# A change to a kernel

A Trainium2 kernel in raw Bass. Each change is traced through the code before it is run; then its result is given, and at the end why.

## The inputs

From the reference program:

~~~python
kernel_name = 'mk_gnn_resnorm_d2_gnn_r8_2656a6'
~~~

The reference program's inputs, by name, type and shape:

~~~text
x: float32 [12500, 32]
src: int32 [200000]
dst: int32 [200000]
edge_attr_3: float32 [200000, 3]
edge_weight: float32 [200000]
L1_gnn_w1: float32 [1, 64]
L1_gnn_b1: float32 [64]
L1_gnn_w2: float32 [64, 384]
L1_gnn_b2: float32 [384]
~~~

## The kernel

This version passes the check below. Parts that the changes do not touch are left out, as marked.

~~~python
import math
from contextlib import ExitStack
import concourse.bass as bass
from concourse import mybir
F32 = mybir.dt.float32
BF16 = mybir.dt.bfloat16
I32 = mybir.dt.int32
ALU = mybir.AluOpType
ACT = mybir.ActivationFunctionType
AX = mybir.AxisListType
P = 128
E = 200000
N = 12500
D = 32
MUL = 8
H = 64
RD = 6 * MUL * MUL
T = 16
COLS = 1568
CR = 1564
BATCHES = COLS // T
PAIRS = BATCHES // 2
NPP = 98
SG = 3
SIZES = (3, 3, 3, 3, 2, 2)
GROUPS = len(SIZES)
FIRST = [sum(SIZES[:g]) for g in range(GROUPS)]
BEYOND = (-4, -3, -1, 0, 1, 3, 4, 5, 5, 6, 6, 8, 8, 9, 11, 11)
NC = 7
CHUNKS = NPP // NC
SPANS = 7
DEEP = 7
FOUND = (3, 4)
FETCHED = tuple(T - n for n in FOUND)
FOUND_PAIR = sum(FOUND)
FETCHED_PAIR = sum(FETCHED)
ALL_FOUND = FOUND_PAIR * (PAIRS - 1)
WHOLE = (T, CR - (BATCHES - 1) * T)
GT = max(FOUND)
AHEAD = 5
BL = 7
LN = NPP // BL
SPAN = COLS // SPANS
SPAN_PAIRS = PAIRS // SPANS
SENTINEL = P * NPP
EPS = 1e-5
SPARE = P * NPP + 1
RC = 92
LAST = P - 1
E_REST = E - LAST * CR
TL = CR - (BATCHES - 1) * T
GROUPS_L = FIRST.index(TL)
N_REST = N - LAST * NPP
C_SS = 0.25
C_SV = 0.25
C_VS = math.sqrt(3.0) / (4.0 * math.sqrt(2.0))
C_A0 = 0.25 / math.sqrt(2.0)
C_A1 = math.sqrt(3.0) / 8.0
C_A2 = 3.0 / 8.0
STEPS = {"layer0": 8, "layer1": 16}
class Steps:
    def __init__(self, eng, sem, base=0):
        self.eng, self.sem, self.base, self.n = eng, sem, base, 0
    def mark(self, ins):
        ins.then_inc(self.sem, 1)
        self.n += 1
    def settle(self):
        self.eng.wait_ge(self.sem, self.base + self.n)
def build_program(nc, x, src, dst, edge_attr, edge_weight, w1, b1, w2, b2, out):
    with ExitStack() as ctx:
        def sb(name, shape, dt=F32):
            return ctx.enter_context(nc.sbuf_tensor(name, shape, dt))
        def sem(name):
            return ctx.enter_context(nc.semaphore(name))
        def pair(name):
            return [sem(f"{name}_{k}") for k in range(2)]
        def dram(name, shape):
            return nc.dram_tensor(name, shape, F32, kind="Internal").ap()
# ... lines 79 to 84 left out
        sorted_d = dram("sorted_d", (P * CR, 6))
        src_all = sb("src_all", [P, COLS + 2 * DEEP * T], I32)
        dst_i = sb("dst_i", [P, COLS], I32)
        dst_f = sb("dst_f", [P, COLS])
        rest_f = sb("rest_f", [P, COLS])
        same = sb("same", [P, COLS])
        unit = sb("unit", [P, COLS, 3])
        inv_len = sb("inv_len", [P, COLS])
        w_sb = sb("w_sb", [P, COLS])
        x_room = sb("x_room", [P, T * D * MUL])
        x_sb = x_room[:, 0:NPP * D].rearrange("p (j f) -> p j f", f=D)
        x1_sb = sb("x1_sb", [P, NPP, D])
# ... lines 97 to 189 left out
        ps_r = ctx.enter_context(nc.psum_tensor("ps_r", [P, 2, 3, 512], F32))
        ps_m = ctx.enter_context(nc.psum_tensor("ps_m", [P, 2, 512], F32))
# ... lines 192 to 202 left out
        loaded_attr = sem("loaded_attr")
# ... lines 204 to 209 left out
        dve_step = sem("dve_step")
        u_step = sem("u_step")
        next_loaded = sem("next_loaded")
        lensq_ready = sem("lensq_ready")
        len_ready = sem("len_ready")
# ... lines 215 to 234 left out
        frame_ready = sem("frame_ready")
        frame_stored = sem("frame_stored")
# ... lines 237 to 289 left out
        def unsorted(eng):
            eng.wait_ge(flag_ready, 1)
            return eng.value_load(flag[0:1, 0:1], min_val=0, max_val=E) > 0
        def spread(ap, axis, n):
            a = ap.unsqueeze(axis)
            shape = list(a.shape)
            shape[axis] = n
            return a.to_broadcast(shape)
        def load_nodes_or_edges(eng, tile, flat, per, done):
            full = flat[0:LAST * per].rearrange("(p t) -> p t", t=per)
            eng.dma_start(tile[0:112, 0:per], full[0:112, :]).then_inc(done, 16)
            eng.dma_start(tile[112:LAST, 0:per], full[112:LAST, :]).then_inc(done, 16)
            rest = flat.shape[0] - LAST * per
            eng.dma_start(tile[LAST:P, 0:rest], flat[LAST * per:].unsqueeze(0)).then_inc(done, 16)
        frame_rows = frame_d
        run_rows = [r.rearrange("(p t) f -> p (t f)", p=P) for r in (run1_d, run2_d)]
        x1_rows = x1_d.rearrange("(p j) f -> p (j f)", p=P)
        @block.sync
        def _(sp):
# ... lines 309 to 322 left out
            load_nodes_or_edges(sp, unit[:, :, :].rearrange("p t c -> p (t c)"),
                                edge_attr.rearrange("e c -> (e c)"), 3 * CR, loaded_attr)
            sp.dma_start(w2_sb[0:H, :], w2).then_inc(loaded_net, 16)
            sp.dma_start(w2_sb[H:H + 1, :], b2.unsqueeze(0)).then_inc(loaded_net, 16)
            sp.dma_start(w1_col[:, :], w1.rearrange("a h -> h a")).then_inc(loaded_net, 16)
            sp.dma_start(b1_col[:, :], b1.unsqueeze(1)).then_inc(loaded_net, 16)
            with sp.If(unsorted(sp)):
                sp.wait_ge(u_start, 2)
                sp.dma_start(start_d[0:P * NPP, :].rearrange("(p j) a -> p (j a)", p=P), upto[:, :]
# ... lines 332 to 334 left out
                sp.dma_start(heads6[0:LAST, :], sorted_d.rearrange("(p t) c -> p (t c)", p=P)[1:P, 0:6]
                             ).then_inc(u_heads, 16)
                with sp.Fori(0, CR // RC) as c:
                    sp.wait_ge(u_chunk_free, c + 1)
                    sp.dma_start(chunk6.rearrange("p t c -> p (t c)"),
                                 sorted_d.rearrange("(p t) c -> p (t c)", p=P)[:, bass.ds(c * (RC * 6), RC * 6)]
                                 ).then_inc(u_chunk, 16)
            for c in range((COLS + P - 1) // P):
                w = min(P, COLS - c * P)
                sp.wait_ge(w_copied, c + 1)
                sp.dma_start(weight_t[c * P:c * P + w, :], wt_out[c % 2][0:w, :]).then_inc(w_stored[c % 2], 16)
            def store_frames(n):
                sp.wait_ge(frame_ready, n + 1)
                sp.dma_start(frame_rows[:, n * SPAN * 9:(n + 1) * SPAN * 9],
                             frame_s.rearrange("p t c a -> p (t c a)")).then_inc(frame_stored, 16)
            def layer0(i):
                for k in range(2):
                    b = 2 * i + k
                    sp.wait_ge(runs_turned, b + 1)
                    n = TL if isinstance(i, int) and b == BATCHES - 1 else T
                    sp.dma_start(run_rows[0][:, bass.ds(b * (T * D), n * D)],
                                 runs_t[k][:, 0:n, :].rearrange("p t f -> p (t f)")
                                 ).then_inc(runs_stored[k], 16)
            for n in range(SPANS):
                store_frames(n)
                with sp.Fori(n * SPAN_PAIRS, min((n + 1) * SPAN_PAIRS, PAIRS - 1)) as i:
                    layer0(i)
            layer0(PAIRS - 1)
            def nodes0(i):
                for k in range(2):
                    c = 2 * i + k
                    sp.wait_ge(nout_ready[0], c + 1)
                    sp.dma_start(x1_rows[:, bass.ds(c * (NC * D), NC * D)],
                                 nout[k][:, :, :].rearrange("p j f -> p (j f)")
                                 ).then_inc(nout_stored[0][k], 16)
            with sp.Fori(0, CHUNKS // 2) as i:
                nodes0(i)
            def back_frame(b, k):
                if not isinstance(b, int) or b > 1:
                    sp.wait_ge(back_ready, b - 1)
                sp.dma_start(frame_b[k][:, :, :, :].rearrange("p t c a -> p (t c a)"),
                             frame_rows[:, bass.ds(b * (T * 9), T * 9)]).then_inc(frame_b_loaded[k], 16)
            def store_runs2(b, k):
                sp.wait_ge(runs_turned, BATCHES + b + 1)
                n = TL if isinstance(b, int) and b == BATCHES - 1 else T
                sp.dma_start(run_rows[1][:, bass.ds(b * (T * D), n * D)],
                             runs_t[k][:, 0:n, :].rearrange("p t f -> p (t f)")).then_inc(runs_stored[k], 16)
            def layer1(i):
                for k in range(2):
                    b = 2 * i + k
                    if not isinstance(b, int) or b > 1:
                        sp.wait_ge(radial_ready, T * (b - 1))
                        sp.wait_ge(rotated_in, b - 1)
                    else:
                        sp.wait_ge(ngot_used[0], CHUNKS)
                        sp.wait_ge(w_stored[0], 16 * 7)
                        sp.wait_ge(w_stored[1], 16 * 6)
                        sp.wait_ge(frame_stored, 16 * SPANS)
                    sp.dma_start(hid[k][0:H, :],
                                 weight_t[bass.ds(b * T, T), :].rearrange("t p -> (t p)").partition_broadcast(H)
                                 ).then_inc(hid_loaded[k], 16)
                    sp.dma_start(frame[k][:, :, :, :].rearrange("p t c a -> p (t c a)"),
                                 frame_rows[:, bass.ds(b * (T * 9), T * 9)]).then_inc(frame_loaded[k], 16)
                    if not isinstance(b, int) or b > 0:
                        back_frame(b - 1, 1 - k)
# ... lines 400 to 409 left out
            def nodes1(i):
                for k in range(2):
                    c = 2 * i + k
                    sp.wait_ge(nout_ready[1], c + 1)
                    for lo, hi in ((0, 112), (112, LAST)):
                        sp.dma_start(out_rows[lo:hi, bass.ds(c * (NC * D), NC * D)],
                                     nout[k][lo:hi, :, :].rearrange("p j f -> p (j f)")
                                     ).then_inc(nout_stored[1][k], 16)
# ... lines 418 to 425 left out
        def _(pool):
# ... lines 427 to 429 left out
            pool.affine_select(out=ident[:, :], in_=ident[:, :], compare_op=ALU.not_equal, fill=1.0,
                               base=0, pattern=[[-1, P]], channel_multiplier=1).then_inc(consts_made, 1)
            pool.iota(node_i[:, :], pattern=[[1, NPP]], base=0, channel_multiplier=NPP).then_inc(consts_made, 1)
            pool.memset(before_p[:, :], 1.0).then_inc(pool_step, 1)
            pool.wait_ge(pool_step, 2)
            pool.affine_select(out=before_p[:, :], in_=before_p[:, :], compare_op=ALU.is_gt, fill=0.0,
                               base=0, pattern=[[1, P]], channel_multiplier=-1).then_inc(consts_made, 1)
            pool.iota(first_i[:, :], pattern=[[NPP, P]], base=0, channel_multiplier=0).then_inc(consts_made, 1)
            pool.iota(block_row_i[:, :], pattern=[[P, BL]], base=0, channel_multiplier=1).then_inc(consts_made, 1)
            pool.iota(spare_i[:, :], pattern=[[0, 1]], base=SPARE, channel_multiplier=1).then_inc(consts_made, 1)
            pool.wait_ge(consts_made, 6)
            pool.memset(unit[96:P, E_REST:COLS, :], 1.0).then_inc(other_pads_set, 1)
            pool.wait_ge(other_pads_set, 1)
            pool.memset(unit[0:96, CR:COLS, :], 1.0).then_inc(other_pads_set, 1)
            pool.wait_ge(other_pads_set, 2)
            pool.memset(w2_sb[H:P, :], 0.0).then_inc(other_pads_set, 1)
            with pool.If(unsorted(pool)):
# ... lines 447 to 459 left out
                pool.wait_ge(first_resorted, 1)
            def layer0(i, first, last=False):
                for q in range(2):
                    if not first:
                        pool.wait_ge(idx_deep_ready, 2 * (i - 1) + q + 1)
                    for k in range(DEEP):
                        if not (first and q == 0):
                            pool.wait_ge(terms1_ready, DEEP * (2 * i + q - 1) + k + 1)
                            pool.wait_ge(got1_landed[k], 16 * (FETCHED_PAIR * i + q * FETCHED[k % 2]))
                        pool.sem_inc(pool_go, 1)
                        pair, odd = DEEP * i + (DEEP * q + k) // 2, (DEEP * q + k) % 2
                        found_earlier = FOUND_PAIR * (pair - AHEAD // 2) - (0 if odd else FOUND[1])
                        whole = last and q == 1 and k >= DEEP - 2
                        for t in range(WHOLE[odd] if whole else FETCHED[odd]):
                            if t < FETCHED[odd] and not (first and DEEP * q + k < AHEAD):
                                pool.wait_ge(found_steps, (BL - 1) * found_earlier
                                             + (t + 1) * (BL - 1) * FOUND[1 - odd] // FETCHED[odd])
                                pool.sem_inc(pool_go, 1)
                            pool.indirect_dma_start(got_deep[k][:, t, :], None, x,
                                                    bass.IndirectOffsetOnAxis(ap=idx_deep[q][:, k * T + t:k * T + t + 1],
                                                                              axis=0)
                                                    ).then_inc(got1_landed[k], 16)
# ... lines 482 to 485 left out
            def runs_in_dram(layer):
                pool.wait_ge(runs_stored[0], 16 * PAIRS * (layer + 1))
                pool.wait_ge(runs_stored[1], 16 * PAIRS * (layer + 1))
            def nodes_in_dram():
                pool.wait_ge(nout_stored[0][0], 16 * (CHUNKS // 2))
                pool.wait_ge(nout_stored[0][1], 16 * (CHUNKS // 2))
            def nodes(layer, table):
                for c in range(CHUNKS):
                    if c > 2:
                        pool.wait_ge(ngot_used[layer], c - 2)
                        pool.sem_inc(pool_go, 1)
                    for j in range(c * NC, (c + 1) * NC):
                        pool.indirect_dma_start(ngot[c % 2][:, c // 2, j - c * NC, :], None, table,
                                                bass.IndirectOffsetOnAxis(ap=pos[:, j:j + 1], axis=0)
                                                ).then_inc(ngot_landed[c], 16)
# ... lines 501 to 505 left out
            nodes(0, run1_d)
            def layer1(i, rounds, last=False):
                for k in range(2):
                    b = 2 * i + k
# ... lines 510 to 528 left out
            pool.wait_ge(radial_ready, T * (BATCHES - 1) + TL)
            pool.sem_inc(pool_go, 1)
            nodes(1, run2_d)
        @block.scalar
        def _(act):
            for c in range((COLS + P - 1) // P):
                w = min(P, COLS - c * P)
                if c == 4:
                    act.wait_ge(loaded_x, 48)
# ... lines 538 to 543 left out
            def spread_masks(b, k, done):
                act.copy(masks[k][:, :, 1:T],
                         spread(same[:, bass.ds(b * T + 1, T - 1)], 1, D)).then_inc(done, 1)
            def turn_runs(k, done):
                act.copy(runs_t[k][:, :, :], runs[k][:, :, :].rearrange("p f t -> p t f")
                         ).then_inc(done, 1)
            def take_terms(landed, slot, k, n):
                act.wait_ge(got1_landed[slot], landed)
                act.copy(terms0[k][:, :, 0:n], got_deep[slot][:, 0:n, :].rearrange("p t f -> p f t")
                         ).then_inc(terms1_ready, 1)
            def turn0(b, k, pairs_before):
                act.wait_ge(scanned, b + 1)
                if not isinstance(b, int) or pairs_before > 0:
                    act.wait_ge(runs_stored[k], 16 * pairs_before)
                turn_runs(k, runs_turned)
            def layer0(i, first, last=False):
                for j in range(2 * DEEP):
                    b, k, q = 2 * DEEP * i + j, j % 2, j // DEEP
                    if j == (2 if first else 0):
                        if first:
                            turn0(1, 1, 0)
                        act.wait_ge(lensq_ready, i + 1)
                        act.activation(small[:, 0, :], small[:, 0, :], ACT.Sqrt).then_inc(len_ready, 1)
                    if not (first and j < 2):
                        act.wait_ge(scanned, b - 1)
                    spread_masks(b, k, masks1_ready)
                    n = WHOLE[k] if last and j >= 2 * DEEP - 2 else FETCHED[k]
                    take_terms(16 * (FETCHED_PAIR * i + (FETCHED_PAIR if q else FETCHED[k]) + n - FETCHED[k]), j % DEEP, k, n)
                    if not (first and j in (0, 2)):
                        turn0(b - 1, 1 - k, DEEP * i + (j - 1) // 2)
                    if j % DEEP == DEEP - 1:
                        act.copy(idx_deep[q][:, :], src_all[:, bass.ds((2 * i + q + 2) * (DEEP * T), DEEP * T)]
                                 ).then_inc(idx_deep_ready, 1)
            act.wait_ge(same_ready, 1)
            act.wait_ge(w_copied, (COLS + P - 1) // P)
            layer0(0, True)
            with act.Fori(1, SPANS - 1) as i:
                layer0(i, False)
            layer0(SPANS - 1, False, True)
            turn0(BATCHES - 1, 1, PAIRS - 1)
            def nodes(layer):
                with act.Fori(0, CHUNKS // 2) as i:
                    for k in range(2):
                        c = 2 * i + k
                        act.wait_ge(var_ready[layer], c + 1)
                        act.activation(sdev[k][:, :], var[k][:, :], ACT.Sqrt).then_inc(sdev_ready[layer], 1)
            nodes(0)
            def masks2(b, k):
                if not isinstance(b, int) or b > 1:
                    act.wait_ge(scanned, BATCHES + b - 1)
                spread_masks(b, k, masks2_ready)
            def carry_and_turn(b, k):
                act.wait_ge(scanned, BATCHES + b + 1)
                if not isinstance(b, int) or b > 1:
                    act.wait_ge(runs_stored[k], 8 * (2 * PAIRS + b - k))
                else:
                    act.wait_ge(runs_stored[k], 16 * PAIRS)
                turn_runs(k, runs_turned)
            def relu(k, loads):
                act.wait_ge(hid_loaded[k], 16 * loads)
                act.activation(hid[k][0:H, :], hid[k][0:H, :], ACT.Relu, bias=b1_col[:, :],
                               scale=w1_col[:, :]).then_inc(hid_ready, 1)
            def layer1(i, last=False):
                for k in range(2):
                    b = 2 * i + k
# ... lines 609 to 612 left out
                    if not isinstance(b, int) or b > 1:
                        act.wait_ge(multiplied, GROUPS * (b - 1))
                    act.copy(f_along[k][:, 0:n, :, 0, :], spread(got[k][:, 0:n, 0:MUL], 2, 2)).then_inc(f0_copied, 1)
                    act.copy(idx[k][:, :], src_all[:, bass.ds((b + 2) * T, T)]).then_inc(idx_ready, 1)
                    act.wait_ge(rotated_in, b + 1)
                    act.copy(f_across[k][:, 0:n, 1, 0, :], f_across[k][:, 0:n, 0, 1, :]).then_inc(turned_copied, 1)
# ... lines 619 to 636 left out
        def _(pe):
            pe.wait_ge(worse_ready, 1)
            pe.matmul(ps_m[0:1, 0, 0:1], worse[:, :], ones[:, 0:1], start=True, stop=True).then_inc(worse_summed, 1)
            pe.wait_ge(loaded_w, 48)
            pe.wait_ge(consts_made, 6)
            with pe.If(unsorted(pe)):
                pe.wait_ge(u_hot, 1)
                pe.matmul(ps_r[:, 0, 0, 0:NPP], hot_p[1][:, 0, :], hot_p[1][:, 0, 0:NPP], start=True, stop=False,
                          skip_group_check=True).then_inc(u_hot_free, 1)
                with pe.Fori(0, BATCHES) as b:
                    pe.wait_ge(u_hot, b + 2)
# ... lines 648 to 651 left out
                pe.matmul(ps_r[:, 0, 0, 0:NPP], hot_p[1][:, 0, :], hot_p[1][:, 0, 0:NPP], start=False, stop=True,
                          skip_group_check=True).then_inc(u_hot_free, 1)
                pe.wait_ge(u_local, 1)
                pe.matmul(ps_r[:, 1, 0, 0:1], before_p[:, :], tail[:, 0:1], start=True, stop=True).then_inc(u_base, 1)
                with pe.Fori(0, CR) as t:
                    pe.wait_ge(u_column, t + 1)
# ... lines 658 to 667 left out
            counts = ps_r[:, 0, 0, 0:NPP]
            def count(b, k, first, last):
                pe.wait_ge(hot_ready, b + 1)
                for t in range(T):
                    mm = pe.matmul(counts, hot_p[k][:, t, :], hot_j[k][:, t, :],
                                   start=(first and t == 0), stop=(last and t == T - 1),
                                   skip_group_check=True)
                mm.then_inc(hot_counted, 1)
# ... lines 676 to 686 left out
            def find(i, k):
                b = 2 * i + k
                pe.wait_ge(hot_s_ready, b + 1)
                for g in range(FOUND[k]):
# ... lines 691 to 700 left out
                    mm.then_inc(found_ready, 1)
            def layer0(i, first, last):
                for k in range(2):
                    b = 2 * i + k
                    if not (last and k == 1):
                        spread_codes(i + k, 1 - k)
                    find(i, k)
                    count(b, k, first and k == 0, False)
# ... lines 709 to 718 left out
            pe.matmul(ps_r[:, 1, 0, 0:1], before_p[:, :], upto[:, NPP - 1:NPP], start=True, stop=True
                      ).then_inc(base_ready, 1)
            def nodes(i, layer, first):
                for k in range(2):
                    c = 2 * i + k
                    pe.wait_ge(pick_ready[layer], c + 1)
                    if not first:
                        pe.wait_ge(ngot_used[layer], c - 1)
                    for j in range(NC):
                        mm = pe.matmul(ps_m[:, k, j * D:(j + 1) * D], pick[k][:, j, :], tail[:, :],
                                       start=True, stop=True)
                    mm.then_inc(carry_ready[layer], 1)
# ... lines 731 to 734 left out
            def add_halves(b, k, vs):
                if vs[0] == 0:
                    pe.wait_ge(halves_ready, GROUPS * (b + 1))
                    if not isinstance(b, int) or b > 1:
                        pe.wait_ge(scanned, BATCHES + b - 1)
                for v in vs:
                    mm = pe.matmul(terms2[k].rearrange("p o t -> p t o"), ident[:, :], halves[k][:, v, :, :],
                                   start=(v == 0), stop=(v == MUL - 1))
                if vs[-1] == MUL - 1:
                    mm.then_inc(summed, 1)
            def add_last_halves(lo, hi):
                pe.wait_ge(halves_ready, GROUPS * (BATCHES - 1) + (FIRST + [T]).index(hi))
                for v in range(MUL):
                    mm = pe.matmul(terms2[1].rearrange("p o t -> p t o")[:, lo:hi, :], ident[:, :], halves[1][:, v, lo:hi, :],
                                   start=(v == 0), stop=(v == MUL - 1))
                if hi == TL:
                    mm.then_inc(summed, 1)
            def add_axes(b, k, back=back, n=T):
                pe.wait_ge(back_ready, b + 1)
                for a in range(3):
                    mm = pe.matmul(terms2[k][:, MUL:D, :].rearrange("p (u i) t -> p t i u", i=3)[:, 0:n], ident[:, :],
                                   back[:, a, 0:n], start=(a == 0), stop=(a == 2))
                mm.then_inc(axes_summed, 1)
            def radial(b, k, g):
                if not isinstance(b, int) or b > 0 or g > 1:
                    pe.wait_ge(multiplied, GROUPS * b + g - 1)
                for t in range(SIZES[g]):
                    col = (FIRST[g] + t) * P
                    pe.matmul(ps_r[:, g % 2, t, 0:RD], hid[k][:, col:col + P], wc[:, :], start=True, stop=True
                              ).then_inc(radial_ready, 1)
            def layer1(i, last=False):
                for k in range(2):
                    b = 2 * i + k
# ... lines 768 to 804 left out
        def _(dve):
# ... lines 806 to 815 left out
            def first_indices(done):
                for q in range(2):
                    done(dve.tensor_copy(idx_deep[q][:, :], src_all[:, q * DEEP * T:(q + 1) * DEEP * T]))
                for k in range(2):
                    done(dve.tensor_copy(idx[k][:, :], src_all[:, k * T:(k + 1) * T]))
                done(dve.tensor_copy(src_all[:, COLS:COLS + 2 * DEEP * T], src_all[:, 0:2 * DEEP * T]))
# ... lines 822 to 825 left out
            s.settle()
            dve.tensor_reduce(worse[:, :], rest_f[:, :], AX.X, ALU.add).then_inc(worse_ready, 1)
            dve.wait_ge(loaded_src, 48)
            first_indices(s.mark)
# ... lines 830 to 854 left out
            def make_hot(b, k):
                cut = bass.ds(b * T, T)
                s.mark(dve.tensor_tensor(hot_p[k][:, :, :], spread(iota, 1, T),
                                         spread(dst_p[:, cut], 2, P), ALU.is_equal))
                return dve.tensor_tensor(hot_j[k][:, :, :], spread(iota[:, 0:NPP], 1, T),
                                         spread(dst_j[:, cut], 2, NPP), ALU.is_equal)
            def rounds(n, per, body):
                start = s.base + s.n
                with dve.Fori(0, n) as i:
                    s.base, s.n = start + i * per, 0
                    body(i)
                    assert s.n == per, (body.__name__, s.n)
                s.base, s.n = start + n * per, 0
            def sort_edges():
                dve.wait_ge(loaded_src, 48)
                dve.wait_ge(loaded_attr, 48)
                dve.wait_ge(loaded_w, 48)
                split_dst()
                dve.memset(hot_p[1][:, :, :], 0.0).then_inc(u_hot, 1)
                def count_batch(b):
                    dve.wait_ge(u_hot_free, b + 1)
                    make_hot(b, 0).then_inc(u_hot, 1)
# ... lines 877 to 924 left out
                def take_chunk(c):
                    cut = bass.ds(c * RC, RC)
                    dve.wait_ge(u_chunk, 16 * (c + 1))
                    s.mark(dve.tensor_scalar(src_all[:, cut], chunk6[:, :, 0], 0.0, None, ALU.add))
                    s.mark(dve.tensor_scalar(dst_f[:, cut], chunk6[:, :, 1], 0.0, None, ALU.add))
                    s.mark(dve.tensor_scalar(w_sb[:, cut], chunk6[:, :, 2], 0.0, None, ALU.add))
                    dve.tensor_scalar(unit[:, cut, :], chunk6[:, :, 3:6], 0.0, None, ALU.add
                                      ).then_inc(u_chunk_free, 1)
# ... lines 933 to 955 left out
            def split_src():
# ... lines 957 to 965 left out
                for size, high in ((NPP, r), (LN, a128)):
# ... lines 967 to 977 left out
                    s.settle()
                    dve.tensor_scalar(high, quot, 1.0 if size == NPP else float(P), None, ALU.mult).then_inc(codes_ready, 1)
                dve.tensor_copy(l, node_f).then_inc(codes_ready, 1)
            split_src()
            s.mark(dve.memset(runs[1][:, :, T - 1:T], 0.0))
            for k in range(2):
                s.mark(dve.memset(masks[k][:, :, 0:1], 0.0))
            def make_wc():
                dve.wait_ge(loaded_net, 64)
                blocks = w2_sb[:, 0:3 * MUL * MUL].rearrange("h (q u v) -> h q u v", q=3, u=MUL)
                vec = w2_sb[:, 3 * MUL * MUL:RD].rearrange("h (u v m) -> h u v m", u=MUL, m=3)
                scalars, axis, across = (wc[:, 128 * n:128 * (n + 1)].rearrange("h (v u) -> h u v", u=MUL) for n in range(3))
                a0 = wtmp[:, :].rearrange("h (u v) -> h u v", u=MUL)
                s.mark(dve.tensor_scalar(a0, vec[:, :, :, 0], C_A0, None, ALU.mult))
                s.mark(dve.tensor_scalar(scalars[:, :, 0:MUL], blocks[:, 0], C_SS, None, ALU.mult))
                s.mark(dve.tensor_scalar(scalars[:, :, MUL:2 * MUL], blocks[:, 1], C_SV, None, ALU.mult))
                s.mark(dve.tensor_scalar(axis[:, :, 0:MUL], blocks[:, 2], C_VS, None, ALU.mult))
                s.mark(dve.tensor_scalar(across[:, :, MUL:2 * MUL], vec[:, :, :, 1], -C_A1, None, ALU.mult))
                s.settle()
                s.mark(dve.scalar_tensor_tensor(axis[:, :, MUL:2 * MUL], vec[:, :, :, 2],
                                                C_A2 * 2.0 / 3.0, a0, ALU.mult, ALU.add))
                dve.scalar_tensor_tensor(across[:, :, 0:MUL], vec[:, :, :, 2], -C_A2 / 3.0, a0,
                                         ALU.mult, ALU.add).then_inc(wc_ready, 1)
            def split_x():
                dve.wait_ge(loaded_x, 48)
                dve.wait_ge(parts_ready, 1)
                s.mark(dve.tensor_tensor(left, x_blocks, hi, ALU.subtract))
                s.settle()
                dve.tensor_copy(mid, left).then_inc(parts_ready, 1)
                dve.wait_ge(parts_ready, 2)
                dve.wait_ge(w_copied, (COLS + P - 1) // P)
                dve.tensor_tensor(lo, left, mid, ALU.subtract).then_inc(parts_ready, 1)
            def make_hot_s(i, k):
                b, n = 2 * i + k, FOUND[k]
                if not isinstance(b, int) or b > 1:
                    dve.wait_ge(found_ready, FOUND_PAIR * i - (0 if k else FOUND[1]))
                dve.wait_ge(rows_ready, b + 1)
                dve.tensor_tensor(hot_s[k].rearrange("p g a e -> p a g e"),
                                  spread(rows[:, 0:n * P].rearrange("p (g e) -> p g e", g=n), 1, BL),
                                  block_row[:, :].unsqueeze(2).unsqueeze(3).to_broadcast([P, BL, n, P]),
                                  ALU.is_equal).then_inc(hot_s_ready, 1)
            def select(i, k):
                b, n, found_earlier = 2 * i + k, FOUND[k], FOUND_PAIR * i + k * FOUND[0]
                for g in range(n):
                    dve.wait_ge(found_ready, found_earlier + g + 1)
                    dve.tensor_tensor(chosen[:, g], found[g % 3].rearrange("p (f l) -> p f l", f=D),
                                      spread(hot_l[:, g, :], 1, D), ALU.mult).then_inc(selected, 1)
                dve.wait_ge(selected, found_earlier + n)
                dve.wait_ge(terms1_ready, b + 1)
                s.mark(dve.tensor_reduce(terms0[k][:, :, T - n:T].rearrange("p f g -> p g f"),
                                         chosen[:, 0:n], AX.X, ALU.add))
                s.settle()
            def make_frames(n):
                if n > 0:
                    dve.wait_ge(frame_stored, 16 * n)
                cut = unit[:, n * SPAN:(n + 1) * SPAN, :]
                n0, n1, n2 = (cut[:, :, c] for c in (1, 2, 0))
                f = frame_s
                sign, inv, n0i, n1i, sn0 = (small[:, c, :] for c in range(5))
                length, squares = small[:, 0, :], f[:, :, 0, :]
                s.mark(dve.tensor_tensor(squares, cut, cut, ALU.mult))
                s.settle()
                dve.tensor_reduce(length, squares, AX.X, ALU.add).then_inc(lensq_ready, 1)
                dve.wait_ge(len_ready, n + 1)
                s.mark(dve.reciprocal(length, length))
                s.settle()
                s.mark(dve.tensor_tensor(cut, cut, spread(length, 2, 3), ALU.mult))
                s.settle()
                s.mark(dve.tensor_scalar(sign, n2, 0.0, 2.0, ALU.is_ge, ALU.mult))
                s.settle()
                s.mark(dve.tensor_scalar(sign, sign, -1.0, None, ALU.add))
                s.settle()
                s.mark(dve.tensor_tensor(inv, sign, n2, ALU.add))
                s.mark(dve.tensor_tensor(sn0, sign, n0, ALU.mult))
                s.settle()
                s.mark(dve.reciprocal(inv, inv))
                s.settle()
                s.mark(dve.tensor_tensor(n0i, n0, inv, ALU.mult))
                s.mark(dve.tensor_tensor(n1i, n1, inv, ALU.mult))
                s.settle()
                s.mark(dve.tensor_tensor(inv, sn0, n0i, ALU.mult))
                s.mark(dve.tensor_tensor(f[:, :, 0, 2], n1, n0i, ALU.mult))
                s.mark(dve.tensor_tensor(f[:, :, 1, 2], n1, n1i, ALU.mult))
                s.settle()
                s.mark(dve.scalar_tensor_tensor(f[:, :, 1, 1], f[:, :, 0, 2], -1.0, sign, ALU.mult, ALU.mult))
                s.mark(dve.tensor_scalar(f[:, :, 0, 1], inv, -1.0, 1.0, ALU.mult, ALU.add))
                s.mark(dve.tensor_tensor(f[:, :, 1, 2], sign, f[:, :, 1, 2], ALU.subtract))
                s.settle()
                s.mark(dve.tensor_scalar(f[:, :, 0, 2], f[:, :, 0, 2], -1.0, None, ALU.mult))
                s.mark(dve.tensor_scalar(f[:, :, 2, 1], sn0, -1.0, None, ALU.mult))
                s.mark(dve.tensor_scalar(f[:, :, 2, 2], n1, -1.0, None, ALU.mult))
                s.mark(dve.tensor_copy(f[:, :, 0:2, 0], cut[:, :, 1:3]))
                s.mark(dve.tensor_copy(f[:, :, 2, 0], n2))
                s.settle()
                dve.sem_inc(frame_ready, 1)
            def scan(b, k):
                carry(b, k, terms0[k])
                scan_terms(k, terms0[k])
            def carry(b, k, added):
                s.mark(dve.scalar_tensor_tensor(added[:, :, 0], runs[1 - k][:, :, T - 1], same[:, bass.ds(b * T, 1)],
                                                added[:, :, 0], ALU.mult, ALU.add))
                s.settle()
            def scan_terms(k, added):
                dve.tensor_tensor_scan(runs[k][:, :, :].rearrange("p f t -> p (f t)"),
                                       masks[k][:, :, :].rearrange("p f t -> p (f t)"),
                                       added.rearrange("p f t -> p (f t)"),
                                       0.0, ALU.mult, ALU.add).then_inc(scanned, 1)
            def layer0(i, first, last=False):
                for k in range(2):
                    b = 2 * i + k
                    if not first:
                        dve.wait_ge(hot_counted, b - 1)
                    make_hot(b, k).then_inc(hot_ready, 1)
                    n = FOUND[k]
                    s.mark(dve.tensor_tensor(hot_l[:, 0:n, :], spread(iota[:, 0:LN], 1, n),
                                             spread(code_l[:, bass.ds(i * FOUND_PAIR + k * FOUND[0], n)], 2, LN), ALU.is_equal))
                    if not (last and k == 1):
                        make_hot_s(i + k, 1 - k)
                    s.settle()
                    if not (first and k == 0):
                        dve.wait_ge(scanned, b)
                    select(i, k)
                    dve.wait_ge(masks1_ready, b + 1)
                    if not first:
                        dve.wait_ge(runs_turned, b - 1)
                    scan(b, k)
            def loop(body, count, peeled=1):
                s.base, s.n = s.base + s.n, 0
                for i in range(peeled):
                    body(i, i == 0)
                start = s.base + s.n
                per = STEPS[body.__name__]
                with dve.Fori(peeled, count) as i:
                    s.base, s.n = start + (i - peeled) * per, 0
                    body(i, False)
                    assert s.n == per, (body.__name__, s.n)
                s.base, s.n = start + (count - peeled) * per, 0
            split_x()
            dve.wait_ge(parts_ready, 3)
            dve.wait_ge(codes_ready, 4)
            s.settle()
            make_hot_s(0, 0)
            layer0(0, True)
            make_wc()
            dve.wait_ge(loaded_attr, 48)
            make_frames(0)
            for n in range(SPANS):
                if n > 0:
                    make_frames(n)
                start, first_pair, per = s.base + s.n, max(n * SPAN_PAIRS, 1), STEPS["layer0"]
                end_pair = min((n + 1) * SPAN_PAIRS, PAIRS - 2)
                with dve.Fori(first_pair, end_pair) as i:
                    s.base, s.n = start + (i - first_pair) * per, 0
                    layer0(i, False)
                    assert s.n == per, s.n
                s.base, s.n = start + (end_pair - first_pair) * per, 0
            layer0(PAIRS - 2, False, True)
            def scan_whole(b):
                k = b % 2
                dve.wait_ge(scanned, b)
                dve.wait_ge(terms1_ready, b + 1)
                dve.wait_ge(masks1_ready, b + 1)
                dve.wait_ge(runs_turned, b - 1)
                scan(b, k)
            for b in (BATCHES - 2, BATCHES - 1):
                dve.wait_ge(hot_counted, b - 1)
                make_hot(b, b % 2).then_inc(hot_ready, 1)
            scan_whole(BATCHES - 2)
            dve.wait_ge(hot_counted, BATCHES)
            s.mark(dve.tensor_copy(deg[:, :], ps_r[:, 0, 0, 0:NPP]))
            s.settle()
            dve.tensor_tensor_scan(upto[:, :], ones[:, :], deg[:, :], 0.0, ALU.mult, ALU.add
                                   ).then_inc(local_ready, 1)
            dve.wait_ge(base_ready, 1)
# ... lines 1152 to 1160 left out
            s.mark(dve.tensor_scalar(goes_on[:, :], goes_on[:, :], -1.0, None, ALU.add))
            s.mark(dve.tensor_scalar(goes_on_j[:, :], node[:, :], node[:, 0:1], None, ALU.subtract))
            s.settle()
            s.mark(dve.tensor_scalar(goes_on_j[:, :], goes_on_j[:, :], goes_on[:, 0:1], -1.0, ALU.subtract, ALU.mult))
            s.mark(dve.tensor_scalar(inv_deg[:, :], upto[:, :], -1.0, 0.0, ALU.add, ALU.max))
            s.settle()
            dve.tensor_copy(pos[:, :], inv_deg[:, :]).then_inc(pos_ready, 1)
# ... lines 1168 to 1175 left out
            def nodes(layer):
                weight = (inv_deg, has_edge)[layer]
                old = (x_sb, x1_sb)[layer]
                def chunks():
                    for c in range(CHUNKS):
                        i, k = c // 2, c % 2
                        cut = slice(c * NC, (c + 1) * NC)
                        dve.tensor_tensor(pick[k][:, :, :], spread(first_node[:, :], 1, NC),
                                          spread(goes_on_j[:, cut], 2, P), ALU.is_equal
                                          ).then_inc(pick_ready[layer], 1)
                        dve.wait_ge(ngot_landed[c], 16 * NC * (layer + 1))
                        dve.wait_ge(carry_ready[layer], c + 1)
                        if c > 1:
                            dve.wait_ge(nout_stored[layer][k], (16, 32)[layer] * i)
                        o = nout[k][:, :, :]
                        dve.tensor_tensor(o, ngot[k][:, i, :, :],
                                          ps_m[:, k, 0:NC * D].rearrange("p (j f) -> p j f", f=D), ALU.add
                                          ).then_inc(ngot_used[layer], 1)
                        dve.wait_ge(ngot_used[layer], c + 1)
                        s.mark(dve.tensor_tensor(o, o, spread(weight[:, cut], 2, D), ALU.mult))
                        s.settle()
                        s.mark(dve.tensor_tensor(o, o, old[:, cut, :], ALU.add))
                        s.settle()
                        s.mark(dve.tensor_reduce(mean[:, :], o, AX.X, ALU.add))
                        s.settle()
                        s.mark(dve.tensor_scalar(mean[:, :], mean[:, :], -1.0 / D, None, ALU.mult))
                        s.settle()
                        s.mark(dve.tensor_tensor(o, o, spread(mean[:, :], 2, D), ALU.add))
                        s.settle()
                        s.mark(dve.tensor_tensor(nsq[:, :, :], o, o, ALU.mult))
                        s.settle()
                        s.mark(dve.tensor_reduce(var[k][:, :], nsq[:, :, :], AX.X, ALU.add))
                        s.settle()
                        dve.tensor_scalar(var[k][:, :], var[k][:, :], 1.0 / D, EPS, ALU.mult, ALU.add
                                          ).then_inc(var_ready[layer], 1)
                        dve.wait_ge(sdev_ready[layer], c + 1)
                        s.mark(dve.reciprocal(rstd[:, :], sdev[k][:, :]))
                        s.settle()
                        s.mark(dve.tensor_tensor(o, o, spread(rstd[:, :], 2, D), ALU.mult))
                        s.settle()
                        dve.tensor_scalar(x1_sb[:, cut, :], o, 0.0, None, ALU.add).then_inc(nout_ready[layer], 1)
                dve.wait_ge(scanned, BATCHES * (layer + 1))
                dve.tensor_copy(tail[:, :], runs[1][:, :, TL - 1]).then_inc(tail_ready[layer], 1)
                chunks()
            dve.wait_ge(loaded_x, 48)
            nodes(0)
            dve.wait_ge(tail_ready[0], 1)
            dve.wait_ge(ngot_used[0], CHUNKS)
            for k in range(2):
                s.mark(dve.memset(hid[k][H:P, :], 0.0))
            s.settle()
            for k in range(2):
                dve.memset(hid[k][H:H + 1, :], 1.0).then_inc(hid_padded, 1)
            def turn_back(b, k, back=back, shared=True, n=T):
                dve.wait_ge(summed, b + 1)
                if isinstance(b, int):
                    dve.wait_ge(frame_b_loaded[k], 16 * (b // 2 + 1))
                else:
                    dve.wait_ge(frame_b_loaded[k], 8 * (b - k + 2))
                if shared and (not isinstance(b, int) or b > 0):
                    dve.wait_ge(axes_summed, b)
                m = terms2[k].rearrange("p o t -> p t o")
                for a in range(3):
                    ins = dve.tensor_tensor(back[:, a, 0:n], spread(m[:, 0:n, MUL * (a + 1):MUL * (a + 2)], 2, 3),
                                            spread(frame_b[k][:, 0:n, :, a], 3, MUL), ALU.mult)
                    if a < 2:
                        s.mark(ins)
                ins.then_inc(back_ready, 1)
            def halve(b, k, g):
                q = g % 2
                dve.wait_ge(multiplied, GROUPS * b + g + 1)
                if g == 0 and (not isinstance(b, int) or b > 1):
                    dve.wait_ge(summed, b - 1)
                size = SIZES[g]
                dve.tensor_tensor(halves[k][:, :, FIRST[g]:FIRST[g] + size, :].rearrange("p v t (b u) -> p (t b) v u", u=MUL),
                                  prod[q][:, 0:size, :, 0:MUL, :].rearrange("p t b v u -> p (t b) v u"),
                                  prod[q][:, 0:size, :, MUL:2 * MUL, :].rearrange("p t b v u -> p (t b) v u"), ALU.add).then_inc(halves_ready, 1)
            def scan2(b, k):
                dve.wait_ge(axes_summed, b + 1)
                dve.wait_ge(masks2_ready, b + 1)
                dve.wait_ge(runs_turned, BATCHES + b - 1)
                dve.wait_ge(scanned, BATCHES + b)
                carry(b, k, terms2[k])
                scan_terms(k, terms2[k])
            def layer1(i, first, last=False):
                for k in range(2):
                    b = 2 * i + k
# ... lines 1263 to 1312 left out
_INS = ['x', 'src', 'dst', 'edge_attr_3', 'edge_weight', 'L1_gnn_w1', 'L1_gnn_b1', 'L1_gnn_w2', 'L1_gnn_b2']
def kernel(**inputs):
# ... lines 1315 to 1320 left out
    for name in _INS:
        a = _np.ascontiguousarray(inputs[name])
        arrays[f"in_{name}_dram"] = a
        args.append(nc.dram_tensor(f"in_{name}_dram", a.shape, _mybir.dt.from_np(a.dtype), kind="ExternalInput").ap())
    args.append(nc.dram_tensor("out_0_dram", (N, D), _mybir.dt.float32, kind="ExternalOutput").ap())
# ... lines 1326 to 1329 left out
~~~

## The check

Each version is built for the chip and then run in the instruction-level simulator with its race detector on. The run must end, and the outputs must be finite and agree with the reference within bounds. A version can fail by a data race, a semaphore race, a deadlock, NaN or inf, wrong values, a read of memory that it has not written, or a refusal by the build. The simulator fills memory that was never written with NaN and refuses most reads of bytes that still belong to an earlier tile.

## Change 1, to the kernel above

~~~diff
--- before.py
+++ after.py
@@ -57,7 +57,7 @@
 C_A0 = 0.25 / math.sqrt(2.0)
 C_A1 = math.sqrt(3.0) / 8.0
 C_A2 = 3.0 / 8.0
-STEPS = {"layer0": 8, "layer1": 16}
+STEPS = {"layer0": 8, "layer1": 16, "frames": 21}
 class Steps:
     def __init__(self, eng, sem, base=0):
         self.eng, self.sem, self.base, self.n = eng, sem, base, 0
@@ -356,10 +356,11 @@
                                  runs_t[k][:, 0:n, :].rearrange("p t f -> p (t f)")
                                  ).then_inc(runs_stored[k], 16)
             for n in range(SPANS):
+                with sp.Fori(n * SPAN_PAIRS, min((n + 1) * SPAN_PAIRS, PAIRS - 2)) as i:
+                    layer0(i)
                 store_frames(n)
-                with sp.Fori(n * SPAN_PAIRS, min((n + 1) * SPAN_PAIRS, PAIRS - 1)) as i:
-                    layer0(i)
-            layer0(PAIRS - 1)
+            for i in (PAIRS - 2, PAIRS - 1):
+                layer0(i)
             def nodes0(i):
                 for k in range(2):
                     c = 2 * i + k
@@ -559,9 +560,8 @@
             def layer0(i, first, last=False):
                 for j in range(2 * DEEP):
                     b, k, q = 2 * DEEP * i + j, j % 2, j // DEEP
-                    if j == (2 if first else 0):
-                        if first:
-                            turn0(1, 1, 0)
+                    if j == 2:
+                        turn0(b - 1, 1, DEEP * i)
                         act.wait_ge(lensq_ready, i + 1)
                         act.activation(small[:, 0, :], small[:, 0, :], ACT.Sqrt).then_inc(len_ready, 1)
                     if not (first and j < 2):
@@ -569,7 +569,7 @@
                     spread_masks(b, k, masks1_ready)
                     n = WHOLE[k] if last and j >= 2 * DEEP - 2 else FETCHED[k]
                     take_terms(16 * (FETCHED_PAIR * i + (FETCHED_PAIR if q else FETCHED[k]) + n - FETCHED[k]), j % DEEP, k, n)
-                    if not (first and j in (0, 2)):
+                    if not (j == 2 or first and j == 0):
                         turn0(b - 1, 1 - k, DEEP * i + (j - 1) // 2)
                     if j % DEEP == DEEP - 1:
                         act.copy(idx_deep[q][:, :], src_all[:, bass.ds((2 * i + q + 2) * (DEEP * T), DEEP * T)]
@@ -1027,49 +1027,58 @@
                 s.mark(dve.tensor_reduce(terms0[k][:, :, T - n:T].rearrange("p f g -> p g f"),
                                          chosen[:, 0:n], AX.X, ALU.add))
                 s.settle()
-            def make_frames(n):
-                if n > 0:
-                    dve.wait_ge(frame_stored, 16 * n)
-                cut = unit[:, n * SPAN:(n + 1) * SPAN, :]
+            def frame_piece(n, piece):
+                cut = unit[:, bass.ds(n * SPAN, SPAN), :]
                 n0, n1, n2 = (cut[:, :, c] for c in (1, 2, 0))
                 f = frame_s
                 sign, inv, n0i, n1i, sn0 = (small[:, c, :] for c in range(5))
                 length, squares = small[:, 0, :], f[:, :, 0, :]
-                s.mark(dve.tensor_tensor(squares, cut, cut, ALU.mult))
-                s.settle()
-                dve.tensor_reduce(length, squares, AX.X, ALU.add).then_inc(lensq_ready, 1)
-                dve.wait_ge(len_ready, n + 1)
-                s.mark(dve.reciprocal(length, length))
-                s.settle()
-                s.mark(dve.tensor_tensor(cut, cut, spread(length, 2, 3), ALU.mult))
-                s.settle()
-                s.mark(dve.tensor_scalar(sign, n2, 0.0, 2.0, ALU.is_ge, ALU.mult))
-                s.settle()
-                s.mark(dve.tensor_scalar(sign, sign, -1.0, None, ALU.add))
-                s.settle()
-                s.mark(dve.tensor_tensor(inv, sign, n2, ALU.add))
-                s.mark(dve.tensor_tensor(sn0, sign, n0, ALU.mult))
-                s.settle()
-                s.mark(dve.reciprocal(inv, inv))
-                s.settle()
-                s.mark(dve.tensor_tensor(n0i, n0, inv, ALU.mult))
-                s.mark(dve.tensor_tensor(n1i, n1, inv, ALU.mult))
-                s.settle()
-                s.mark(dve.tensor_tensor(inv, sn0, n0i, ALU.mult))
-                s.mark(dve.tensor_tensor(f[:, :, 0, 2], n1, n0i, ALU.mult))
-                s.mark(dve.tensor_tensor(f[:, :, 1, 2], n1, n1i, ALU.mult))
-                s.settle()
-                s.mark(dve.scalar_tensor_tensor(f[:, :, 1, 1], f[:, :, 0, 2], -1.0, sign, ALU.mult, ALU.mult))
-                s.mark(dve.tensor_scalar(f[:, :, 0, 1], inv, -1.0, 1.0, ALU.mult, ALU.add))
-                s.mark(dve.tensor_tensor(f[:, :, 1, 2], sign, f[:, :, 1, 2], ALU.subtract))
-                s.settle()
-                s.mark(dve.tensor_scalar(f[:, :, 0, 2], f[:, :, 0, 2], -1.0, None, ALU.mult))
-                s.mark(dve.tensor_scalar(f[:, :, 2, 1], sn0, -1.0, None, ALU.mult))
-                s.mark(dve.tensor_scalar(f[:, :, 2, 2], n1, -1.0, None, ALU.mult))
-                s.mark(dve.tensor_copy(f[:, :, 0:2, 0], cut[:, :, 1:3]))
-                s.mark(dve.tensor_copy(f[:, :, 2, 0], n2))
-                s.settle()
-                dve.sem_inc(frame_ready, 1)
+                if piece == 0:
+                    if not isinstance(n, int) or n > 0:
+                        dve.wait_ge(frame_stored, 16 * n)
+                    s.mark(dve.tensor_tensor(squares, cut, cut, ALU.mult))
+                    s.settle()
+                    dve.tensor_reduce(length, squares, AX.X, ALU.add).then_inc(lensq_ready, 1)
+                if piece == 1:
+                    dve.wait_ge(len_ready, n + 1)
+                    s.mark(dve.reciprocal(length, length))
+                    s.settle()
+                    s.mark(dve.tensor_tensor(cut, cut, spread(length, 2, 3), ALU.mult))
+                    s.settle()
+                if piece == 2:
+                    s.mark(dve.tensor_scalar(sign, n2, 0.0, 2.0, ALU.is_ge, ALU.mult))
+                    s.settle()
+                    s.mark(dve.tensor_scalar(sign, sign, -1.0, None, ALU.add))
+                    s.settle()
+                    s.mark(dve.tensor_tensor(inv, sign, n2, ALU.add))
+                    s.mark(dve.tensor_tensor(sn0, sign, n0, ALU.mult))
+                    s.settle()
+                if piece == 3:
+                    s.mark(dve.reciprocal(inv, inv))
+                    s.settle()
+                    s.mark(dve.tensor_tensor(n0i, n0, inv, ALU.mult))
+                    s.settle()
+                if piece == 4:
+                    s.mark(dve.tensor_tensor(n1i, n1, inv, ALU.mult))
+                    s.settle()
+                    s.mark(dve.tensor_tensor(inv, sn0, n0i, ALU.mult))
+                    s.mark(dve.tensor_tensor(f[:, :, 0, 2], n1, n0i, ALU.mult))
+                    s.mark(dve.tensor_tensor(f[:, :, 1, 2], n1, n1i, ALU.mult))
+                    s.settle()
+                if piece == 5:
+                    s.mark(dve.scalar_tensor_tensor(f[:, :, 1, 1], f[:, :, 0, 2], -1.0, sign, ALU.mult, ALU.mult))
+                    s.mark(dve.tensor_scalar(f[:, :, 0, 1], inv, -1.0, 1.0, ALU.mult, ALU.add))
+                    s.mark(dve.tensor_tensor(f[:, :, 1, 2], sign, f[:, :, 1, 2], ALU.subtract))
+                    s.settle()
+                    s.mark(dve.tensor_scalar(f[:, :, 0, 2], f[:, :, 0, 2], -1.0, None, ALU.mult))
+                    s.settle()
+                if piece == 6:
+                    s.mark(dve.tensor_scalar(f[:, :, 2, 1], sn0, -1.0, None, ALU.mult))
+                    s.mark(dve.tensor_scalar(f[:, :, 2, 2], n1, -1.0, None, ALU.mult))
+                    s.mark(dve.tensor_copy(f[:, :, 0:2, 0], cut[:, :, 1:3]))
+                    s.mark(dve.tensor_copy(f[:, :, 2, 0], n2))
+                    s.settle()
+                    dve.sem_inc(frame_ready, 1)
             def scan(b, k):
                 carry(b, k, terms0[k])
                 scan_terms(k, terms0[k])
@@ -1117,20 +1126,24 @@
             dve.wait_ge(codes_ready, 4)
             s.settle()
             make_hot_s(0, 0)
-            layer0(0, True)
-            make_wc()
-            dve.wait_ge(loaded_attr, 48)
-            make_frames(0)
-            for n in range(SPANS):
-                if n > 0:
-                    make_frames(n)
-                start, first_pair, per = s.base + s.n, max(n * SPAN_PAIRS, 1), STEPS["layer0"]
-                end_pair = min((n + 1) * SPAN_PAIRS, PAIRS - 2)
-                with dve.Fori(first_pair, end_pair) as i:
-                    s.base, s.n = start + (i - first_pair) * per, 0
-                    layer0(i, False)
-                    assert s.n == per, s.n
-                s.base, s.n = start + (end_pair - first_pair) * per, 0
+            def layer0_span(n, first=False):
+                for q in range(SPAN_PAIRS):
+                    layer0(n * SPAN_PAIRS + q, first and q == 0)
+                    if first and q == 0:
+                        make_wc()
+                        dve.wait_ge(loaded_attr, 48)
+                    frame_piece(n, q)
+            layer0_span(0, True)
+            start, per = s.base + s.n, SPAN_PAIRS * STEPS["layer0"] + STEPS["frames"]
+            with dve.Fori(1, SPANS - 1) as n:
+                s.base, s.n = start + (n - 1) * per, 0
+                layer0_span(n)
+                assert s.n == per, s.n
+            s.base, s.n = start + (SPANS - 2) * per, 0
+            for q in range(SPAN_PAIRS):
+                frame_piece(SPANS - 1, q)
+                if q < SPAN_PAIRS - 2:
+                    layer0((SPANS - 1) * SPAN_PAIRS + q, False)
             layer0(PAIRS - 2, False, True)
             def scan_whole(b):
                 k = b % 2
@@ -1218,6 +1231,7 @@
                 dve.tensor_copy(tail[:, :], runs[1][:, :, TL - 1]).then_inc(tail_ready[layer], 1)
                 chunks()
             dve.wait_ge(loaded_x, 48)
+            dve.wait_ge(frame_stored, 16 * SPANS)
             nodes(0)
             dve.wait_ge(tail_ready[0], 1)
             dve.wait_ge(ngot_used[0], CHUNKS)
~~~

### Trace

1. The diff, in order.
   - `STEPS` gains `"frames": 21`.
   - Sync queue: each span's run stores now come before `store_frames(n)`. The loop is capped at `PAIRS - 2`, and pairs 47 and 48 are issued after it.
   - Scalar `layer0`: the Sqrt on `small[:, 0, :]` moves from j == 0 to j == 2 for spans after the first, behind `turn0(b - 1, 1, DEEP * i)`. The later `turn0` is skipped at j == 2.
   - `make_frames` becomes `frame_piece(n, piece)` with seven pieces, on `unit`, `small`, `frame_s`, `lensq_ready`, `len_ready`, `frame_stored`, `frame_ready`, `dve_step`.
   - Vector driver: `layer0_span` puts one piece after each pair; `Fori(1, SPANS - 1)` covers spans; the last span is unrolled.
   - A wait `frame_stored >= 16 * SPANS` is added before `nodes(0)`.

2. Constants: BATCHES = 98, PAIRS = 49, SPANS = 7, SPAN = 224, SPAN_PAIRS = 7, TL = 1564 - 1552 = 12. Frame marks by piece are 1, 2, 4, 2, 4, 4, 4, which sum to 21. `layer0` marks per batch: hot_p, hot_l, the reduce in `select`, and `carry`, four; a pair gives 8. One span gives 7 * 8 + 21 = 77, which equals `per`. After the loop the base is start + 5 * 77, matching spans 1 to 5. The extra marks of `make_wc` fall in span 0, before `start` is taken. The assert holds and no `settle` target is off.

3. Pair coverage on the vector engine. Span 0 runs pairs 0..6, the loop runs 7..41, the tail runs 42..46 (q < 5), then pair 47, then batches 96 and 97 through `scan_whole`. Every batch is scanned once and in order. On the sync queue n = 0..5 stores pairs 0..41, n = 6 stores 42..46, then 47 and 48 with integer `i`, so `b == BATCHES - 1` still picks n = 12. Counts per `runs_stored[k]` remain 49 * 16.

4. Do the reordered operations inside the frame computation keep their dependences?
   - Piece 0 writes squares and settles; the reduce raises `lensq_ready`. Scalar's Sqrt waits for it and raises `len_ready`; piece 1 waits `n + 1`. That chain also orders the reduce's read of `f[:, :, 0, :]` before later writes there.
   - Piece 1 settles after `cut * length`, so piece 2 may overwrite slot 0 as `sign`.
   - Piece 3 settles `inv` and `n0i`. Piece 4 computes `n1i` from `inv`, settles, then overwrites `inv`.
   - Piece 5 reads `f[:, :, 0, 2]` for entry (1,1), settles, then negates it.
   - Piece 6 fills (2,1), (2,2), (0:2,0), (2,0), settles and increments.

   The nine entries are (0,1), (0,2), (1,1), (1,2) from pieces 4 and 5 and five from piece 6. All are written before `frame_ready`. The Trainium skill's VectorE page warns that the DRAIN does not protect a same-engine read after write; each dependent pair here has a semaphore wait between.

5. Can frame_s be overwritten during its store? Piece 0 of span n waits `frame_stored >= 16 * n`. Store n waits `frame_ready >= n + 1`, raised only by piece 6 of span n. At most one frame store is in flight, so 16 * n is met only by the full completion of the n earlier stores. No mixed increments can meet the wait.

6. Deadlock, span 0. Scalar at j = 0 and 1 delivers masks and terms for batches 0 and 1, and `turn0(0)`. At j = 2 `turn0(1, 1, 0)` waits `scanned >= 2` with no store wait (integer b, zero pairs). Vector finishes pair 0, `make_wc`, the attribute wait and piece 0. `lensq_ready` is 1, Sqrt runs, then masks and terms of batch 2 follow, which vector needs for pair 1. No cycle.

7. Deadlock, middle span 3 (batches 42..55). Vector's batch 42 needs `runs_turned >= 41` and batch 43 needs 42. Scalar at j = 0 gives terms for batch 42, then `turn0(41)`, giving 42 turns. At j = 1 it gives terms for 43 and `turn0(42)`, which waits `runs_stored[0] >= 16 * 21`. Sync stores pair 20 once `runs_turned` is 42, so that is met without store_frames(2). Then sync waits `frame_ready >= 3`, raised after pair 20 by piece 6, which waits for nothing external. Vector's piece 0 of span 3 waits `frame_stored >= 48`, met by that store. Scalar at j = 2 calls `turn0(43, 1, 21)`, needing `scanned >= 44` and `runs_stored[1] >= 336`; both come from finished work. Then `lensq_ready >= 4` arrives from piece 0. Vector's pair 22 needs mask 44, issued after the Sqrt. The chain advances.

8. Last span. Vector issues piece 0 before pair 42, waiting `frame_stored >= 96`. Does store 5 depend on pair 42? Sync first needs `runs_turned >= 84`; `turn0(83)` is at scalar i = 6, j = 0, behind `take_terms` of batch 84 and `scanned >= 83`. Batch 84's terms depend on gathers. Pool waits `terms1_ready` for the slot's earlier batch, 77, and `found_steps` for pair 42 - 2 = 40 or earlier. Those pairs are finished, so the gather is not held by pair 42. The increments of `found_steps` are in left-out lines; the printed target only concerns earlier pairs. Scalar then reaches the turn, sync stores, and piece 0 proceeds. Pair 42 runs, piece 1 waits `len_ready >= 7`, and scalar's j = 2 needs `scanned >= 86`, which pair 42 supplied. This closes.

9. Tail stores: store_frames(6) follows pair 46, requiring `runs_turned >= 94`. `turn0(93)` occurs after terms of batch 94, which pool can fetch ahead. Pieces 5 and 6 follow pair 46 and need no store. Vector's pair 47 then goes on. The new wait for 112 before `nodes(0)` is met by store 6, whose inputs are long finished.

10. Turns: j == 2 formerly gave `turn0(b - 1, 1, 7 * i + 0)`; the new call has the same arguments, once per batch. `turn0` ahead of `spread_masks(14i + 2)` needs, of the scans, only 14i and 14i + 1, which do not use that mask. Last span: b = 86, b - 1 = 85, 42 pairs before, correct.

11. `small` and partly built `frame_s` now stay live across `layer0`. Is either shared with chosen, hot tiles or runs? Their allocations are left out (lines 97 to 189), so this cannot be settled; printed uses of `small` in layer 0 are only frame pieces and Sqrt. `unit` is likewise touched only by frames in this phase. Dynamic `unit[:, bass.ds(n * SPAN, SPAN), :]` is a legal step-one cut, bounds 6 * 224 + 224 = 1568.

12. Forecast: no printed line gives a fault. The riskiest new access is piece 0 writing squares into `frame_s` while the previous store may read it; `dve.wait_ge(frame_stored, 16 * n)` closes it. The remaining doubt is unseen aliasing of `small`, now live across pairs.

Verdict before the run: it passes the check (chance of passing: 80 in 100).

### Result

The version passed the check. It also gave the right result on a Trainium2 chip.

## Why change 1 passed

A near version failed with a data race:

~~~text
RaceCondition: Single-core race (core 0)
WRITE(x1_sb) without proper synchronization with prior op READ(x1_sb) that updates frame_stored to 112, but this WRITE only waited on frame_stored >= 96. The prior op is SDMA packets on HWDGE queue of SP (qSPDynamicHW) engines 0,1,2,3,4,5,6,7,8,9,10,11,12,13,14,15 (#138 on engine 0).
Prior Instruction I-330 :  SP DMACopy wait:S[frame_ready]>=7 out=[dt.float32@frame_d_set+12096:[[14112, 128], [1, 2016]]] in=[dt.float32@x1_sb_set:[[3136, 128], [1, 2016]]] queue=qSPDynamicHW mode=Copy oob_is_err=True cce_op=AluOpType.bypass single_packet=False ant_dge_precooked=True  update:S[frame_stored]+=16
[cut]
~~~

From that version to this one:

~~~diff
--- before.py
+++ after.py
@@ -357,10 +357,9 @@
                                  ).then_inc(runs_stored[k], 16)
             for n in range(SPANS):
-                with sp.Fori(n * SPAN_PAIRS, min((n + 1) * SPAN_PAIRS, PAIRS - 1)) as i:
+                with sp.Fori(n * SPAN_PAIRS, min((n + 1) * SPAN_PAIRS, PAIRS - 2)) as i:
                     layer0(i)
-                if n < SPANS - 1:
-                    store_frames(n)
-            layer0(PAIRS - 1)
-            store_frames(SPANS - 1)
+                store_frames(n)
+            for i in (PAIRS - 2, PAIRS - 1):
+                layer0(i)
             def nodes0(i):
                 for k in range(2):
@@ -1233,4 +1232,5 @@
                 chunks()
             dve.wait_ge(loaded_x, 48)
+            dve.wait_ge(frame_stored, 16 * SPANS)
             nodes(0)
             dve.wait_ge(tail_ready[0], 1)
~~~

The fragile place is the reuse of `frame_s`'s bytes. The near version's message shows the last frame store reading `x1_sb_set`: rows of 3136 elements (98 * 32), of which it reads 2016 (224 * 9). So `frame_s` lies in `x1_sb`, although its allocation is not printed. `nodes(0)` writes those bytes through `dve.tensor_scalar(x1_sb[:, cut, :], o, ...)`.

In the near version Vector had waited only for `frame_stored >= 96`, the `16 * n` of piece 0 with n = 6. Its `store_frames(SPANS - 1)` came after `layer0(PAIRS - 1)`, behind every run store, so waits for the run stores could not cover it. The message names that read, which takes `frame_stored` to 112.

This version adds `dve.wait_ge(frame_stored, 16 * SPANS)` directly before `nodes(0)`. 16 * 7 = 112 is the full count of the seven stores. The rule, a wait for the full increment of the DMA that reads the bytes, comes from the message and the Trainium skill's DMA page.

It also issues the last frame store ahead of pairs 47 and 48. In the original kernel that store preceded the run stores of pairs 42 to 48 on the same queue. Likely this order plus the wait for stored runs protected the bytes there, since Vector printed no wait for 112. The order alone in the new version was not run.

Cycles do not arise: the new wait needs only run stores up to pair 46 and piece 6.

The trace in hindsight. The forecast was right, but the riskiest access was not identified. Step 9 held the deciding fact, "The new wait for 112 before `nodes(0)` is met by store 6", yet took it only as a deadlock question and never asked which write it protects. Step 11 asked about sharing with "chosen, hot tiles or runs", omitted `x1_sb`, and rested on left-out allocations. Step 12 named piece 0's write against the previous store; that wait is sound, but it stops at 96 and does not cover the later write to `x1_sb`. Recounts agree: 21 frame marks, 77 per span, five looped spans, 336 at pair 21, 84 and 94 turns. The pass settles the doubts about `small` and the left-out `found_steps` for the simulator run.

To carry over. When a DMA store is moved later on its queue, or its producer is spread over later work, find the next writer of the source buffer's bytes, aliases included, and check that it waits for the last store's full count, or, as likely in the original kernel, for the full count of stores issued behind it on the same queue that run on all of its SDMA engines, and not merely the count used for reuse inside the loop.
